# A change to a kernel

A Trainium2 kernel in raw Bass. Each change is traced through the code before it is run; then its result is given, and at the end why.

## The inputs

From the reference program:

~~~python
kernel_name = 'mk_seq_postln_d2_jaxref_r8_2be78f'
~~~

The reference program's inputs, by name, type and shape:

~~~text
L0_attn_x: float32 [1, 1024, 512]
L0_attn_A_log: float32 [512, 16]
L0_attn_D: float32 [512]
L0_attn_x_proj_w: float32 [48, 512]
L0_attn_dt_proj_w: float32 [512, 16]
L0_attn_dt_proj_b: float32 [512]
L0_ffn_W_gate: float16 [1792, 512]
L0_ffn_W_up: float16 [1792, 512]
L0_ffn_W_down: float16 [512, 1792]
L1_attn_wq: float32 [512, 512]
L1_attn_wk: float32 [512, 512]
L1_attn_wv: float32 [512, 512]
L1_attn_wo: float32 [512, 512]
L1_ffn_gate_qweight: int32 [64, 1376]
L1_ffn_gate_scales: float16 [4, 1376]
L1_ffn_gate_zeros: int32 [4, 172]
L1_ffn_up_qweight: int32 [64, 1376]
L1_ffn_up_scales: float16 [4, 1376]
L1_ffn_up_zeros: int32 [4, 172]
L1_ffn_down_qweight: int32 [172, 512]
L1_ffn_down_scales: float16 [11, 512]
L1_ffn_down_zeros: int32 [11, 64]
~~~

## The kernel

This version passes the check below. Parts that the changes do not touch are left out, as marked.

~~~python
import concourse.bass as bass
from concourse import mybir
from contextlib import ExitStack
P = 128
T = 1024
TT = T // P
D = 512
DC = D // P
NS = 16
DTR = 16
F0 = 1792
M0 = F0 // P
F1 = 1376
M1 = (F1 + P - 1) // P
TAIL = F1 - (M1 - 1) * P
NH = 32
HD = D // NH
NP = NH // 2
GH = 4
NG = NH // GH
HALF = 512
EPS = 1e-5
WS = 256.0
# ... lines 24 to 29 stand in the diff
    def __init__(self, eng, sem):
        self.eng, self.sem, self.at = eng, sem, 0
    def done(self, ins):
        ins.then_inc(self.sem, 1)
        self.at = self.at + 1
        self.eng.wait_ge(self.sem, self.at)
    def loop(self, i, per):
        self.base = self.at
        self.at = self.base + i * per
    def end(self, passes, per):
        self.at = self.base + passes * per
def build(nc, x_fm, a_log, d_skip, xw, dtw, wg0, wu0, wd0, wq, wk, wv, wo,
          w1_q, w1_s, w1_z, ident, fold, mask, cos, sin, shifts, out):
    f32, f16, bf16, i32, u8 = mybir.dt.float32, mybir.dt.float16, mybir.dt.bfloat16, mybir.dt.int32, mybir.dt.uint8
# ... lines 44 to 46 left out
    ds = bass.ds
    ctx = ExitStack()
    with ctx:
        arena = ctx.enter_context(nc.sbuf_tensor("arena", [P, 200 * 256], f32))
        def view(kb, cols, dt):
            size = 4 if dt in (f32, i32) else 2
            a = int(kb * 256)
            return arena[:, a:a + cols * size // 4].bitcast(dt) if dt != f32 else arena[:, a:a + cols]
        def small(name, shape, dt=f32):
            return ctx.enter_context(nc.sbuf_tensor(name, shape, dt))
        def sem(name):
            return ctx.enter_context(nc.semaphore(name))
        ps = ctx.enter_context(nc.psum_tensor("ps", [P, 8, HALF], f32))
# ... lines 60 to 72 stand in the diff
        dt_in = view(146, T, f32)
        e_, log_e, small_e = view(150, T, f32), view(194, T, f32), view(198, T, f16)
        wg0_sb = view(158, DC * F0, f16).rearrange("p (c m) -> p c m", c=DC)
        wu0_sb = view(172, DC * F0, f16).rearrange("p (c m) -> p c m", c=DC)
        wd0_sb = view(186, M0 * D, f16).rearrange("p (m d) -> p m d", m=M0)
        xtok = view(16, TT * D, f32).rearrange("p (i d) -> p i d", i=TT)
        xh = view(32, DC * T, f16).rearrange("p (c t) -> p c t", c=DC)
        xl = view(40, DC * T, f16).rearrange("p (c t) -> p c t", c=DC)
        hh = view(48, M0 * T, f16).rearrange("p (m t) -> p m t", m=M0)
        hl = view(76, M0 * T, f16).rearrange("p (m t) -> p m t", m=M0)
        sg = view(104, 2 * T, f32).rearrange("p (b t) -> p b t", b=2)
        h32 = view(112, 2 * T, f32).rearrange("p (b t) -> p b t", b=2)
        wraw = view(0, 2 * DC * D, f32).rearrange("p (b c d) -> p b c d", b=2, c=DC)
        wsp = view(120, 4 * 2 * DC * D, f16).rearrange("p (w s c d) -> p w s c d", w=4, s=2, c=DC)
        ident_sb = small("ident_sb", [P, P])
        fold_sb = small("fold_sb", [P, 2 * NS])
        alog_sb = small("alog_sb", [P, DC, NS])
        negA = small("negA", [P, DC, NS])
        dskip_sb = small("dskip_sb", [P, DC])
        series_sb = small("series_sb", [P, 1])
        square_sb = small("square_sb", [P, 1])
        xw_sb = small("xw_sb", [P, DC, 2 * NS + DTR])
        dtw_sb = small("dtw_sb", [2 * NS + DTR + 1, D])
# ... lines 96 to 101 left out
        tok_stack = view(0, 2 * NH * 64, f16).rearrange("p (w h d) -> p w h d", w=2, h=NH)
        rot_a = view(188, 2 * D, f32).rearrange("p (w h d) -> p w h d", w=2, h=NH)
        rot_b = view(192, 2 * D, f32).rearrange("p (w h d) -> p w h d", w=2, h=NH)
        q_st = view(48, NP * T, f16).rearrange("p (r t) -> p r t", r=NP)
        k_st = view(80, NP * T, f16).rearrange("p (r t) -> p r t", r=NP)
# ... lines 107 to 109 left out
        v_ring = [view(kb, TT * GH * 32, f32).rearrange("p (i a d) -> p i a d", i=TT, a=GH) for kb in (172, 176)]
        k_pad = [view(kb, GH * T, f16).rearrange("p (a t) -> p a t", a=GH) for kb in (112, 120)]
# ... lines 112 to 129 left out
        ld_tab, tables_made = sem("ld_tab"), sem("tables_made")
        q_proj, k_proj, v_proj = sem("q_proj"), sem("k_proj"), sem("v_proj")
        roped, rope_summed, stack_high, stack_low, stacks_set = (
            sem("roped"), sem("rope_summed"), sem("stack_high"), sem("stack_low"), sem("stacks_set"))
        q_turned, k_turned, q_kept, k_kept, v_kept = (
            sem("q_turned"), sem("k_turned"), sem("q_kept"), sem("k_kept"), sem("v_kept"))
        pads_zeroed, v_ones = sem("pads_zeroed"), sem("v_ones")
        k_first = [sem(f"k_first{i}") for i in range(TT)]
        k_padded = [[sem(f"k_padded{slot}_{half}") for half in range(2)] for slot in range(2)]
        v_ringed, ring_full, ring_read = sem("v_ringed"), sem("ring_full"), sem("ring_read")
        m_joined, m_negated, m_rows, r_made = sem("m_joined"), sem("m_negated"), sem("m_rows"), sem("r_made")
        st_full, exp_done, pv_step, o_kept = sem("st_full"), sem("exp_done"), sem("pv_step"), sem("o_kept")
        o_turned, oh_done, ol_done = sem("o_turned"), sem("oh_done"), sem("ol_done")
# ... lines 143 to 186 left out
        def group_order(side):
# ... lines 188 to 200 left out
            while main or side:
# ... lines 202 to 211 left out
                if s <= m + SIDE_FIRST:
                    step = side.pop(0)
                    cols = sum(x[2] for x in SEARCH[step[2]][2]) if step[0] == "search" else 0
                    pe_at = s + (cols * col if cols else 0.45)
                    dve.append(max(dve[-1], pe_at) + (0.4 if step[0] == "out" else 0.0) + 0.07 + (cols or HALF) * 1.04e-3)
                else:
                    step, cost, after = main.pop(0)
                    pe_at = m + cost
                    if after:
                        act.append(max(act[-1], pe_at) + after)
                        exps_of[step[1]] = act[-1]
                        if step[1] == TT // 2 - 1:
                            padded = pe_at + 3.0
                        if step[:2] == ("keys", 0) and step[2][-1] == GH - 1:
                            act[-1] += 0.9
                            kept = act[-1] + 0.2
                order.append(step)
            return order
        NB = 2 * DC + DC
        w_words = [view(kb, NB * P, i32) for kb in (156, 162)]
        w_scales = [view(kb, NB * P, f16) for kb in (168, 171)]
        w_zeros = [view(kb, NB * P // PACK, i32) for kb in (174, 175)]
        w_nib = view(182, NB * P, i32)
        w_full = view(80, NB * P, f32)
        z_nib = view(196, NB * P // 2, f16).bitcast(u8)
        o_half = view(198, D, f16)
        gu = [view(kb, 2 * 2 * DC * P, f16).rearrange("p (s b n) -> p s b n", s=2, b=2 * DC) for kb in (56, 60)]
        wd1 = view(124, 2 * M1 * D, f16).rearrange("p (s m d) -> p s m d", s=2, m=M1)
        h1h = view(102, M1 * T, f16).rearrange("p (m t) -> p m t", m=M1)
        h1l = view(32, M1 * T, f16).rearrange("p (m t) -> p m t", m=M1)
        sg1 = view(0, 2 * T, f32).rearrange("p (b t) -> p b t", b=2)
        h132 = view(8, 2 * T, f32).rearrange("p (b t) -> p b t", b=2)
        shift_sb = small("shift_sb", [P, 1], i32)
        ld_shift = sem("ld_shift")
        ld_w1 = [sem("ld_w1_0"), sem("ld_w1_1")]
        w1_nib, w1_full, w1_scaled, w1_high, w1_low = (
            sem("w1_nib"), sem("w1_full"), sem("w1_scaled"), sem("w1_high"), sem("w1_low"))
        gate1_done, up1_done, silu1_done, h1_done, h1h_done, h1l_done = (
            sem("gate1_done"), sem("up1_done"), sem("silu1_done"), sem("h1_done"), sem("h1h_done"), sem("h1l_done"))
        out_stored = [sem("out_stored0"), sem("out_stored1")]
        ld_xw, ld_small, ld_w0 = sem("ld_xw"), sem("ld_small"), sem("ld_w0")
        ld_x = [sem(f"ld_x{c}") for c in range(DC)]
        ld_wraw = [sem(f"ld_wraw{w}") for w in range(4)]
# ... lines 255 to 261 stand in the diff
        ln_in, ln_taken, var_done, sdev_done, x_normed = sem("ln_in"), sem("ln_taken"), sem("var_done"), sem("sdev_done"), sem("x_normed")
        x_turned, xh_done, xl_done = sem("x_turned"), sem("xh_done"), sem("xl_done")
        gate_done, up_done, silu_done, h_done, hh_done, hl_done = (
            sem("gate_done"), sem("up_done"), sem("silu_done"), sem("h_done"), sem("hh_done"), sem("hl_done"))
        w_high, w_low = sem("w_high"), sem("w_low")
        dve_own, act_own = sem("dve_own"), sem("act_own")
        block = ctx.enter_context(nc.Block())
        @block.sync
        def _(sp):
            sp.dma_start(xw_sb[:], xw.rearrange("(c p) r -> p c r", p=P)).then_inc(ld_xw, 16)
            for c in range(DC):
                sp.dma_start(xT[:, c, :], x_fm[c * P:(c + 1) * P, :]).then_inc(ld_x[c], 16)
            for dst, src in ((fold_sb[:], fold), (dtw_sb[2 * NS:, :], dtw), (dskip_sb[:], d_skip),
# ... lines 275 to 280 stand in the diff
            sp.wait_ge(ln_in, TT)
            for w, src in enumerate((wq, wk, wv, wo)):
                if w >= 2:
                    sp.wait_ge(w_low, w - 1)
                sp.dma_start(wraw[:, w % 2], src.rearrange("(c p) d -> p c d", p=P)).then_inc(ld_wraw[w], 16)
            for dst, src in ((cos_sb[:], cos.rearrange("(i p) d -> p i d", p=P)),
                             (sin_sb[:], sin.rearrange("(i p) d -> p i d", p=P)), (mask_sb[:], mask)):
                sp.dma_start(dst, src).then_inc(ld_tab, 16)
            def pad_keys(g, slot, half):
                at = slice(half * HALF, (half + 1) * HALF)
                for b in range(2):
                    sp.dma_start(k_pad[slot][64 * b:64 * b + 64, b::2, at],
                                 k_st[64 * b:64 * b + 64, ds(2 * g, 2), at]).then_inc(k_padded[slot][half], 16)
            def put_rows(g, use):
                sp.wait_ge(ring_read, use)
                for b in range(2):
                    for r in range(2):
                        sp.dma_start(q_st[64 * b + 48:64 * b + 49, ds(2 * g + r, 1), :],
                                     m_row[2 * r + b:2 * r + b + 1, :].unsqueeze(1)).then_inc(m_rows, 16)
            sp.wait_ge(pads_zeroed, 1)
            for i in range(TT):
                sp.wait_ge(k_kept, i + 1)
                at = slice(i * P, (i + 1) * P)
                for b in range(2):
                    sp.dma_start(k_pad[0][64 * b:64 * b + 64, b::2, at],
                                 k_st[64 * b:64 * b + 64, 0:2, at]).then_inc(k_first[i], 16)
            sp.wait_ge(pads_zeroed, 2)
            for half in range(2):
                pad_keys(1, 1, half)
            sp.wait_ge(q_kept, TT)
            put_rows(0, turned_at(side_steps(False, 0, True)))
            def sync_body(g, slot, first=False, ahead=True):
                if ahead:
                    sp.wait_ge(st_full, EXPS * g + TT // 2 * GH)
                    pad_keys(g + 2, slot, 0)
                put_rows(g + 1, ring_base(g) + turned_at(side_steps(not first, LEAD, ahead)))
                if ahead:
                    sp.wait_ge(st_full, EXPS * (g + 1))
                    pad_keys(g + 2, slot, 1)
            sync_body(0, 0, first=True)
            with sp.Fori(0, 2) as k:
# ... lines 322 to 325 left out
            sp.dma_start(shift_sb[:], shifts).then_inc(ld_shift, 16)
            def load_tile(m, slot):
                sp.dma_start(w_words[slot][:], w1_q[ds(m, 1)].rearrange("m r n -> (m r) n")).then_inc(ld_w1[slot], 16)
                sp.dma_start(w_scales[slot][:], w1_s[ds(m, 1), :].broadcast_to([P, NB * P])).then_inc(ld_w1[slot], 16)
                sp.dma_start(w_zeros[slot][:], w1_z[ds(m, 1), :].broadcast_to([P, NB * P // PACK])).then_inc(ld_w1[slot], 16)
            sp.wait_ge(v_ringed, NG)
            sp.wait_ge(pv_step, (NG - 1) * TT)
            load_tile(0, 0)
            load_tile(1, 1)
            with sp.Fori(1, M1 // 2) as k:
                for u in range(2):
                    sp.wait_ge(w1_nib, 2 * k + u - 1)
                    sp.wait_ge(w1_scaled, 2 * k + u - 1)
                    load_tile(2 * k + u, u)
            sp.wait_ge(w1_nib, M1 - 2)
            sp.wait_ge(w1_scaled, M1 - 2)
            load_tile(M1 - 1, 0)
            for t in range(TT):
                sp.wait_ge(x_normed, 3 * TT + t + 1)
                sp.dma_start(out[0, t * P:(t + 1) * P, :], xn[:, t % 2, :]).then_inc(out_stored[t % 2], 16)
            for u in range(2):
                sp.wait_ge(out_stored[u], 16 * TT // 2)
        @block.tensor
        def _(pe):
            pe.wait_ge(ld_xw, 16)
            for c in range(DC):
                pe.wait_ge(ld_x[c], 16)
                for h in range(2):
                    last = nc.tensor.matmul(banks(6 + h, 1)[0:2 * NS + DTR, :], xw_sb[:, c, :],
                                            xT[:, c, h * HALF:(h + 1) * HALF], start=(c == 0), stop=(c == DC - 1))
            last.then_inc(xp_done, 1)
            def dt_linear(c):
                for h in range(2):
# ... lines 359 to 411 stand in the diff
            def norm_stage(ln, make, turn=True, straight=False, between=None):
                def produce(t, u, first):
                    if not first:
                        pe.wait_ge(ln_taken if ln else x_normed, TT * max(ln - 1, 0) + t + 1 - len(LN_BANKS[ln]))
                    make(t, LN_BANKS[ln][t % 4] if ln == 0 else u).then_inc(ln_in, 1)
                def turn_tile(t, u, first):
                    pe.wait_ge(x_normed, TT * ln + t + 1)
                    if not first:
                        pe.wait_ge(xl_done, TT * ln + t - 1)
                    for c in range(DC):
                        last = nc.tensor.transpose(ps[:, 2 + u, c * P:(c + 1) * P], xn[:, u, c * P:(c + 1) * P], ident_sb[:])
                    last.then_inc(x_turned, 1)
# ... lines 424 to 429 left out
                if not straight:
                    with pe.Fori(2, TT // 2) as k:
# ... lines 432 to 440 left out
            def turn_residual(t, u):
                for c in range(DC):
                    last = nc.tensor.transpose(ps[:, u, c * P:(c + 1) * P], xT[:, c, t * P:(t + 1) * P], ident_sb[:])
                return last
            pe.wait_ge(y_taken, DC)
            def project(w, src_h, src_l, t, bank, signal):
                for c in range(DC):
                    for part, s in ((src_h, 0), (src_l, 0), (src_h, 1)):
                        last = nc.tensor.matmul(banks(bank, 1), part[:, c, ds(t * P, P)], wsp[:, w, s, c, :],
                                                start=(c == 0 and part is src_h and s == 0), stop=(c == DC - 1 and s == 1))
                return last.then_inc(signal, 1) if signal is not None else last
# ... lines 452 to 456 left out
            def gate_up0(m, u, halves=(0, 1), first=False):
                for w, bank, free, signal in ((wg0_sb, 4 - 4 * u, silu_done, gate_done), (wu0_sb, 6 - 4 * u, h_done, up_done)):
                    if not first:
                        pe.wait_ge(free, m - 1)
                    elif halves == (0,):
                        pe.wait_ge(x_normed, bank + 1)
                    for c in range(DC):
                        for part in (xh, xl):
                            for h in halves:
                                last = nc.tensor.matmul(banks(bank + h, 1), w[:, c, ds(m * P, P)],
                                                        part[:, c, h * HALF:(h + 1) * HALF],
                                                        start=(c == 0 and part is xh), stop=(c == DC - 1 and part is xl))
                    if halves != (0,):
                        last.then_inc(signal, 1)
# ... lines 471 to 481 left out
            def down0(t, u):
                for m in range(M0):
                    if isinstance(t, int) and t == 0 and m == M0 - 1:
                        pe.wait_ge(hl_done, M0)
                    for part in (hh, hl):
                        last = nc.tensor.matmul(banks(u, 1), part[:, m, ds(t * P, P)], wd0_sb[:, m, :],
# ... lines 488 to 495 left out
            def turn_stack(w, t):
                pe.wait_ge(stack_low, 2 * t + w + 1)
                for r in range(NP):
                    last = nc.tensor.transpose(turned[:, r * P:(r + 1) * P],
# ... lines 500 to 506 left out
            def search(g, slot, k, use, n):
                i, _, slices = SEARCH[k]
                bank = ring_slot(use, n)
                for a, key, w, col in slices:
                    dst = ps[:, bank, col:col + w]
                    diag = key + w == P * (i + 1)
                    last = nc.tensor.matmul(dst, q_st[:, ds(2 * g + a // 2, 1), i * P:(i + 1) * P].rearrange("p a t -> p (a t)"),
                                            k_pad[slot][:, a, key:key + w], start=True, stop=not diag)
                    if diag:
                        last = nc.tensor.matmul(dst[:, w - P:w], ident_b[:], mask_b[:], start=False, stop=True)
# ... lines 517 to 538 left out
            def turn_maxima(g, use, n):
                pe.wait_ge(m_negated, g + 1)
                bank = ring_slot(use, n)
                dst = ps[:, bank, :].bitcast(f16)
                for i in range(TT):
                    last = nc.tensor.transpose(dst[0:GH, i * P:(i + 1) * P], m_neg[:, i, :], ident_h[:])
                last.then_inc(ring_full, 1)
            def keys(g, slot, j, heads, e):
                w = T - P * j
                bank = 2 + 2 * (e % 2)
                if not (isinstance(g, int) and g == 0 and e < 2):
                    pe.wait_ge(exp_done, EXPS * g + e - 1)
                for b, a in enumerate(heads):
                    row = ds(2 * g + a // 2, 1)
                    for h in range(2 if w > HALF else 1):
                        lo, hi = h * HALF, min(w, (h + 1) * HALF)
                        dst = ps[:, bank + b + h, 0:hi - lo]
                        last = nc.tensor.matmul(dst, k_pad[slot][:, a, j * P:(j + 1) * P],
                                                q_st[:, row, j * P + lo:j * P + hi].rearrange("p a t -> p (a t)"),
                                                start=True, stop=(h == 1))
                        if h == 0:
                            last = nc.tensor.matmul(dst[:, 0:P], mask_b[:], ident_b[:], start=False, stop=True)
                last.then_inc(st_full, 1)
            def values(slot, j, k):
                pieces = value_pieces(j)
                bank, lo, hi, col = pieces[k]
                for a in range(GH):
                    last = nc.tensor.matmul(ps[32 * a:32 * a + 32, bank, lo:hi], v_ring[slot][:, j, a, :],
# ... lines 567 to 569 left out
            def turn_out(use, n, half):
                bank = ring_slot(use, n)
                for b in range(4):
                    i = 4 * half + b
                    last = nc.tensor.transpose(ps[:, bank, b * P:(b + 1) * P], o_raw[:, i * P:(i + 1) * P], ident_sb[:])
# ... lines 575 to 632 left out
            for t in range(TT):
                if t >= 4:
                    pe.wait_ge(ol_done, t - 3)
                for c in range(DC):
                    last = nc.tensor.transpose(ps[:, 4 + t % 4, c * P:(c + 1) * P], o_tok[:, t, c * P:(c + 1) * P], ident_sb[:])
                last.then_inc(o_turned, 1)
# ... lines 639 to 641 left out
            def gate_up1(m, u, halves=(0, 1), first=False):
                for w, bank, free, signal in ((0, 4 - 4 * u, silu1_done, gate1_done), (1, 6 - 4 * u, h1_done, up1_done)):
                    if not first:
                        pe.wait_ge(free, m - 1)
                    for c in range(DC):
                        for s, part in ((0, x3h), (0, x3l), (1, x3h)):
                            for h in halves:
                                last = nc.tensor.matmul(banks(bank + h, 1), gu[u][:, s, w * DC + c, :],
                                                        part[:, c, h * HALF:(h + 1) * HALF],
                                                        start=(c == 0 and s == 0 and part is x3h), stop=(c == DC - 1 and s == 1))
                    if halves != (0,):
                        last.then_inc(signal, 1)
# ... lines 654 to 663 left out
            with pe.Fori(1, M1 // 2) as k:
# ... lines 665 to 667 left out
            def down1(t, u):
                for m in range(M1):
                    if isinstance(t, int) and t == 0 and m == M1 - 1:
                        pe.wait_ge(h1l_done, M1)
                    for part, s in ((h1h, 0), (h1l, 0), (h1h, 1)):
                        last = nc.tensor.matmul(banks(u, 1), part[:, m, ds(t * P, P)], wd1[:, s, m, :],
                                                start=(m == 0 and part is h1h and s == 0), stop=(m == M1 - 1 and s == 1))
                return last
            pe.wait_ge(silu1_done, M1)
            pe.wait_ge(h1l_done, M1 - 1)
            norm_stage(3, down1, turn=False)
        @block.scalar
        def _(act):
            own = Tally(act, act_own)
            nc.scalar.preload_act_table_set("natural_log_exp_and_others")
            act.wait_ge(ld_small, 5 * 16)
            own.done(nc.scalar.activation(negA[:], alog_sb[:], ACT.Exp))
            nc.scalar.mul(negA[:], negA[:], -1.0).then_inc(negA_done, 1)
            act.wait_ge(negA_done, 1)
# ... lines 687 to 692 stand in the diff
                    if c:
                        act.wait_ge(dt_done, c)
                    nc.scalar.activation(e_[:], banks(DT_BANK[c], 2), ACT.Abs).then_inc(z_abs, 1)
# ... lines 696 to 724 stand in the diff
                    nc.scalar.copy(XH[ln][:, :, ds(t * P, P)], ps[:, 2 + u, :].rearrange("p (c t) -> p c t", c=DC)).then_inc(xh_done, 1)
                def root(t, u):
                    act.wait_ge(var_done, TT * ln + t + 1)
                    nc.scalar.activation(sdev[:, u:u + 1], vare[:, u:u + 1], ACT.Sqrt).then_inc(sdev_done, 1)
                root(0, 0)
                root(1, 1)
                with act.Fori(0, TT // 2 - 1) as k:
                    for u in range(2):
                        if turn:
                            high(2 * k + u, u)
                        root(2 * k + u + 2, u)
                if turn:
# ... lines 737 to 743 left out
            def ffn0(m, u, first):
# ... lines 745 to 747 left out
                nc.scalar.activation(sg[:, u, :], banks(4 - 4 * u, 2), ACT.Silu).then_inc(silu_done, 1)
                act.wait_ge(h_done, m + 1)
                nc.scalar.copy(hh[:, m, :], h32[:, u, :]).then_inc(hh_done, 1)
# ... lines 751 to 753 left out
            with act.Fori(2, M0 // 2) as k:
# ... lines 755 to 758 left out
            nc.scalar.copy(mask_b[:], mask_sb[:]).then_inc(tables_made, 1)
            nc.scalar.copy(ident_b[:], ident_sb[:]).then_inc(tables_made, 1)
            nc.scalar.copy(ident_h[:], ident_sb[:]).then_inc(tables_made, 1)
            nc.scalar.preload_act_table_set("natural_log_exp_and_others")
            def keep_queries(t):
                act.wait_ge(q_turned, t + 1)
                nc.scalar.copy(q_st[:, :, ds(t * P, P)], banks(6, 2).bitcast(f16).rearrange("p (r t) -> p r t", r=NP)).then_inc(q_kept, 1)
            def stack(t, first):
                for w in range(2):
# ... lines 768 to 771 left out
                    nc.scalar.copy(dst[:, :, 0:3:2, :] if w == 0 else dst,
                                   rot_a[:, w].unsqueeze(2).broadcast_to([P, NH, 2, HD])).then_inc(stack_high, 1)
                act.wait_ge(v_proj, t + 1)
                nc.scalar.mul(v_tok[:, t, :], banks(qkv_bank(t, 2), 1), 1.0 / WS).then_inc(v_kept, 1)
# ... lines 776 to 781 left out
            def keep_out(g, use):
                act.wait_ge(pv_step, TT * (g + 1))
                act.wait_ge(ring_read, use)
                nc.scalar.copy(o_raw[:], banks(6, 2)).then_inc(o_kept, 1)
            def body(g, first=False):
                e = 0
                for j in range(TT):
# ... lines 789 to 791 left out
                    for heads in exp_units(j):
                        act.wait_ge(st_full, EXPS * g + e + 1)
                        bank, a = 2 + 2 * (e % 2), heads[0]
# ... lines 795 to 798 left out
                        nc.scalar.activation(dst, src, ACT.Exp, scale=float(HD) ** -0.5).then_inc(exp_done, 1)
# ... lines 800 to 807 left out
            def high_out(t):
                act.wait_ge(o_turned, t + 1)
                nc.scalar.copy(oh[:, :, t * P:(t + 1) * P], ps[:, 4 + t % 4, :].rearrange("p (c t) -> p c t", c=DC)).then_inc(oh_done, 1)
# ... lines 811 to 821 left out
            def ffn1(m, u, first):
# ... lines 823 to 825 left out
                nc.scalar.activation(sg1[:, u, :], banks(4 - 4 * u, 2), ACT.Silu, scale=1.0 / WS).then_inc(silu1_done, 1)
                act.wait_ge(h1_done, m + 1)
                nc.scalar.copy(h1h[:, m, :], h132[:, u, :]).then_inc(h1h_done, 1)
# ... lines 829 to 839 left out
        def _(pool):
            for c in range(DC):
                def step(n, u, first):
                    i = n + NS * c
                    pool.wait_ge(scan_done, i + 1)
                    if c == 0:
                        pool.wait_ge(c_kept, n + 1)
                    if not first:
                        pool.wait_ge(y_added, i - 3)
                    nc.gpsimd.tensor_tensor(hC[u][:], hst[:, u % 2, :], c_all[:, n, :], ALU.mult).then_inc(hc_done, 1)
# ... lines 850 to 870 left out
            def stack(t):
                for w in range(2):
                    pool.wait_ge(roped, 2 * t + w + 1)
                    nc.gpsimd.tensor_tensor(rot_a[:, w], rot_a[:, w], rot_b[:, w], ALU.add).then_inc(rope_summed, 1)
                for w in range(2):
                    pool.wait_ge(stack_high, 2 * t + w + 1)
                    at = 16 if w == 0 else 32
                    nc.gpsimd.tensor_tensor(tok_stack[:, w, :, at:at + HD], rot_a[:, w], tok_stack[:, w, :, 0:HD],
                                            ALU.subtract).then_inc(stack_low, 1)
            with pool.Fori(0, TT) as t:
# ... lines 881 to 885 left out
            def ring_values(g, slot, first=False):
                if not first:
                    pool.wait_ge(pv_step, TT * (g - 1))
                nc.gpsimd.tensor_copy(v_ring[slot][:, :, :, 0:HD],
                                      v_tok[:, :, ds(g * GH * HD, GH * HD)].rearrange("p i (a d) -> p i a d", a=GH)).then_inc(v_ringed, 1)
            ring_values(0, 0, True)
            ring_values(1, 1, True)
            with pool.Fori(1, NG // 2) as k:
                for u in range(2):
                    ring_values(2 * k + u, u)
            for m in range(2):
                pool.wait_ge(w1_full, m + 1)
                nc.gpsimd.tensor_tensor(w_full[:], w_full[:], w_scales[m][:], ALU.mult).then_inc(w1_scaled, 1)
            keep(2)
            with pool.Fori(1, M1 // 2) as k:
                for u in range(2):
                    pool.wait_ge(w1_full, 2 * k + u + 1)
                    nc.gpsimd.tensor_tensor(w_full[:], w_full[:], w_scales[u][:], ALU.mult).then_inc(w1_scaled, 1)
            pool.wait_ge(w1_full, M1)
            nc.gpsimd.tensor_tensor(w_full[:], w_full[:], w_scales[0][:], ALU.mult).then_inc(w1_scaled, 1)
        @block.vector
# ... lines 907 to 913 stand in the diff
            nc.vector.memset(dt_in[2 * NS:4 * NS, :], 1.0).then_inc(consts_made, 1)
            own.done(nc.vector.memset(bc[:], 0.0))
# ... lines 916 to 927 stand in the diff
                elif part == 1:
# ... lines 929 to 971 stand in the diff
                    return banks(LN_BANKS[ln][t % len(LN_BANKS[ln])], 1)
                def take(t):
                    dve.wait_ge(ln_in, TT * ln + t + 1)
                    if scale is None:
                        return
                    dve.wait_ge(x_kept, TT * (ln - 1) + t + 1)
                    src = xtok[:, t, :]
                    if ln == 3:
                        nc.vector.tensor_scalar(o_half[:], bank(t), scale, None, ALU.mult).then_inc(ln_taken, 1)
                        dve.wait_ge(ln_taken, TT * (ln - 1) + t + 1)
                        own.done(nc.vector.tensor_tensor(src, src, o_half[:], ALU.add))
                    else:
                        nc.vector.scalar_tensor_tensor(src, bank(t), scale, src, ALU.mult, ALU.add).then_inc(ln_taken, 1)
                        dve.wait_ge(ln_taken, TT * (ln - 1) + t + 1)
                def stats(t):
                    return nc.vector.bn_stats(st6[:], bank(t) if scale is None else xtok[:, t, :])
                def variance(t, u):
                    own.done(nc.vector.bn_aggr(mv[:, u, :], st6[:]))
                    nc.vector.tensor_scalar(vare[:, u:u + 1], mv[:, u, 1:2], EPS, None, ALU.add).then_inc(var_done, 1)
                def root_taken(t, u):
                    dve.wait_ge(sdev_done, TT * ln + t + 1)
                    own.done(nc.vector.reciprocal(rstd[:], sdev[:, u:u + 1]))
                def normalise(t, u):
                    if ln == 3 and t >= 2:
                        dve.wait_ge(out_stored[u], 16 * (t // 2))
                    elif ln or t >= 2:
# ... lines 998 to 1000 left out
                    src = bank(t) if scale is None else xtok[:, t, :]
                    nc.vector.tensor_scalar(xn[:, u, :], src, mv[:, u, 0:1], rstd[:], ALU.subtract, ALU.mult).then_inc(x_normed, 1)
                def low(t, u):
                    dve.wait_ge(xh_done, TT * ln + t + 1)
                    nc.vector.tensor_tensor(XL[ln][:, :, ds(t * P, P)], ps[:, 2 + u, :].rearrange("p (c t) -> p c t", c=DC),
                                            XH[ln][:, :, ds(t * P, P)], ALU.subtract).then_inc(xl_done, 1)
                take(0)
                own.done(stats(0))
# ... lines 1009 to 1026 left out
            def weight_low(w):
                dve.wait_ge(w_high, w + 1)
                nc.vector.scalar_tensor_tensor(wsp[:, w, 1], wraw[:, w % 2], WS, wsp[:, w, 0], ALU.mult, ALU.subtract).then_inc(w_low, 1)
            def ffn0(m, u, first):
# ... lines 1031 to 1034 left out
                nc.vector.tensor_tensor(h32[:, u, :], sg[:, u, :], banks(6 - 4 * u, 2), ALU.mult).then_inc(h_done, 1)
                dve.wait_ge(hh_done, m + 1)
                nc.vector.tensor_tensor(hl[:, m, :], h32[:, u, :], hh[:, m, :], ALU.subtract).then_inc(hl_done, 1)
# ... lines 1038 to 1045 left out
            def rope(w, t):
# ... lines 1047 to 1054 left out
                nc.vector.tensor_tensor(rot_b[:, w, :, h2:HD], src[:, :, 0:h2], tab(sin_sb, h2, HD), ALU.mult).then_inc(roped, 1)
# ... lines 1056 to 1175 left out
def kernel(**inputs):
# ... lines 1177 to 1188 left out
    def tiles(kind, rows):
        per = P if kind != "zeros" else P // PACK
        at = np.zeros((M1, rows, 3 * DC, per), get["L1_ffn_gate_" + kind].dtype)
        for i, name in enumerate(("gate", "up")):
            a = get[f"L1_ffn_{name}_{kind}"].reshape(DC, rows, -1)
            for m in range(M1):
                part = a[:, :, m * per:(m + 1) * per]
                at[m, :, i * DC:(i + 1) * DC, :part.shape[2]] = part.transpose(1, 0, 2)
        a = get["L1_ffn_down_" + kind]
        for m in range(M1):
            part = a[m * rows:(m + 1) * rows]
# ... lines 1200 to 1222 left out
~~~

## The check

Each version is built for the chip and then run in the instruction-level simulator with its race detector on. The run must end, and the outputs must be finite and agree with the reference within bounds. A version can fail by a data race, a semaphore race, a deadlock, NaN or inf, wrong values, a read of memory that it has not written, or a refusal by the build. The simulator fills memory that was never written with NaN and refuses most reads of bytes that still belong to an earlier tile. The race detector takes semaphore waits and drains, with what follows from them, as order. Queue order serves between TensorE's matmuls and transposes, except in the row-tile case below; on another engine it does not order a compute instruction's write after an earlier compute instruction's read, whatever the distance. It also counts as data races, when nothing orders them, two engines on one PSUM bank and 32-partition quadrant, reads included; two matmuls from different row tiles of one tiling mode into one bank and quadrant; and two Pool instructions in which different Q7 cores both read or both write the same 16 partitions, the cores being counted from each operand's start partition. A wait on an engine's compute instruction covers its earlier compute instructions. Most reads of SBUF or PSUM bytes last written under another tensor's name are refused, padding included.

## Change 1, to the kernel above

~~~diff
--- before.py
+++ after.py
@@ -24,6 +24,8 @@
 PACK = 8
 SERIES = 2.0 ** -7
 DT_BANK = (4, 6, 4, 4)
+TURN_BANK = (2, 4, 4, 4)
+SUB = P // 2
 LN_BANKS = ((4, 5, 6, 7), (0, 1), (0, 1), (0, 1))
 LAG = 4
 class Tally:
@@ -60,13 +62,19 @@
         def banks(a, n):
             return ps[:, a:a + n, :].rearrange("p b n -> p (b n)")
         xT = view(0, DC * T, f32).rearrange("p (c t) -> p c t", c=DC)
-        dt_ = view(16, DC * T, f32).rearrange("p (c t) -> p c t", c=DC)
-        dtx = view(32, DC * T, f32).rearrange("p (c t) -> p c t", c=DC)
+        dt_ = view(16, 2 * T, f32).rearrange("p (c t) -> p c t", c=2)
+        dtx = view(32, T, f32)
+        dtx_tok = [view(kb, 2 * T, f16).rearrange("p (s q d) -> p s q d", s=2, q=TT) for kb in (36, 40)]
+        diag = [view(kb, 2 * TT * SUB, f16).rearrange("p (s q t) -> p s q t", s=2, q=TT)
+                for kb in (24, 26, 28, 30, 44, 46, 140, 142, 154, 172, 174, 176, 178, 180, 182, 184)]
+        b_tok = view(156, 2 * TT * NS, f16).rearrange("p (s q n) -> p s q n", s=2, q=TT)
+        ident64 = view(157, SUB, f16)
+        b_rows = view(128, T, f32)
         c_all = view(48, NS * T, f32).rearrange("p (n t) -> p n t", n=NS)
         dA = view(112, 2 * T, f32).rearrange("p (b t) -> p b t", b=2)
         hst = view(120, 2 * T, f32).rearrange("p (b t) -> p b t", b=2)
         hC = [view(kb, T, f32) for kb in (128, 132, 186, 190)]
-        sel = view(136, 2 * NS * P, bf16).rearrange("p (n m) -> p n m", n=2 * NS)
+        sel = view(136, NS * P, bf16).rearrange("p (n m) -> p n m", n=NS)
         bc = view(144, T, bf16)
         rest = view(108, T, f32)
         mid = view(104, T, bf16)
@@ -255,7 +263,12 @@
         sel_built, consts_made = sem("sel_built"), sem("consts_made")
         xp_done, bc_split, dtin_done, negA_done = sem("xp_done"), sem("bc_split"), sem("dtin_done"), sem("negA_done")
         dtl_done, z_abs, softlog, dt_done = sem("dtl_done"), sem("z_abs"), sem("softlog"), sem("dt_done")
-        b_bcast, c_bcast, c_kept = sem("b_bcast"), sem("c_bcast"), sem("c_kept")
+        c_bcast, c_kept = sem("c_bcast"), sem("c_kept")
+        b_kept, b_turned, b_high, diag_built, ident64_made = (
+            sem("b_kept"), sem("b_turned"), sem("b_high"), sem("diag_built"), sem("ident64_made"))
+        bc_taken = sem("bc_taken")
+        z_pos, dtx_done, dtx_turned, tok_high_done, tok_low_done = (
+            sem("z_pos"), sem("dtx_done"), sem("dtx_turned"), sem("tok_high_done"), sem("tok_low_done"))
         dA_done, dbx_done, scan_done, hc_done = sem("dA_done"), sem("dbx_done"), sem("scan_done"), sem("hc_done")
         y_added, y_taken = sem("y_added"), sem("y_taken")
         x_kept = sem("x_kept")
@@ -275,6 +288,7 @@
                              (alog_sb[:], a_log.rearrange("(c p) n -> p c n", p=P)), (ident_sb[:], ident)):
                 sp.dma_start(dst, src).then_inc(ld_small, 16)
             sp.dma_start(wg0_sb[:], wg0.rearrange("(c p) m -> p c m", p=P)).then_inc(ld_w0, 16)
+            sp.wait_ge(dbx_done, DC * NS)
             sp.dma_start(wu0_sb[:], wu0.rearrange("(c p) m -> p c m", p=P)).then_inc(ld_w0, 16)
             sp.wait_ge(y_added, DC * NS)
             sp.dma_start(wd0_sb[:], wd0.rearrange("(m p) d -> p m d", p=P)).then_inc(ld_w0, 16)
@@ -359,53 +373,72 @@
                     last = nc.tensor.matmul(banks(DT_BANK[c] + h, 1), dtw_sb[2 * NS:, c * P:(c + 1) * P],
                                             dt_in[2 * NS:2 * NS + DTR + 1, h * HALF:(h + 1) * HALF], start=True, stop=True)
                 last.then_inc(dtl_done, 1)
-            def bcast(row, bank, signal):
+            def bcast(n):
                 for h in range(2):
-                    last = nc.tensor.matmul(banks(bank + h, 1), sel[:, row, :], bc[:, h * HALF:(h + 1) * HALF],
+                    last = nc.tensor.matmul(banks(4 + h, 1), sel[:, n, :], bc[:, h * HALF:(h + 1) * HALF],
                                             start=True, stop=True)
-                last.then_inc(signal, 1)
+                last.then_inc(c_bcast, 1)
             def add_y(slot, start, stop):
                 for h in range(2):
                     last = nc.tensor.matmul(banks(6 + h, 1), ident_sb[:], hC[slot][:, h * HALF:(h + 1) * HALF],
                                             start=start, stop=stop)
                 last.then_inc(y_added, 1)
+            def turn_rows():
+                for q in range(TT):
+                    last = nc.tensor.transpose(ps[:, 0, q * NS:(q + 1) * NS], b_rows[0:NS, q * P:(q + 1) * P], ident_sb[0:NS, 0:NS])
+                last.then_inc(b_turned, 1)
+            def turn_dtx(c):
+                pe.wait_ge(dtx_done, c + 1)
+                for q in range(TT):
+                    last = nc.tensor.transpose(ps[:, TURN_BANK[c] + q // 4, (q % 4) * P:(q % 4 + 1) * P], dtx[:, q * P:(q + 1) * P], ident_sb[:])
+                last.then_inc(dtx_turned, 1)
+            def make_dbx(n, c):
+                i = n + NS * c
+                if i >= 2:
+                    pe.wait_ge(scan_done, i - 1)
+                if c == 0:
+                    pe.wait_ge(diag_built, n + 1)
+                if n == 0:
+                    pe.wait_ge(tok_low_done, c + 1)
+                for q in range(TT):
+                    for k, (s, e) in enumerate(((0, 0), (0, 1), (1, 0))):
+                        for r in range(2):
+                            rows = slice(SUB * r, SUB * r + SUB)
+                            last = nc.tensor.matmul(ps[:, 2 * (i % 2) + r, q * SUB:(q + 1) * SUB], dtx_tok[c % 2][rows, s, q, :],
+                                                    diag[n][rows, e, q, :], start=(k == 0), stop=(k == 2))
+                last.then_inc(dbx_done, 1)
             pe.wait_ge(dtin_done, 1)
             pe.wait_ge(ld_small, 5 * 16)
             dt_linear(0)
+            pe.wait_ge(b_kept, 1)
+            turn_rows()
             pe.wait_ge(bc_split, 1)
             dt_linear(1)
             pe.wait_ge(sel_built, 1)
+            pe.wait_ge(z_pos, 1)
+            bcast(0)
+            turn_dtx(0)
             for c in range(DC):
-                if c and c + 1 < DC:
-                    if c == 1:
-                        pe.wait_ge(c_kept, NS)
-                    else:
-                        pe.wait_ge(dt_done, c + 1)
-                    dt_linear(c + 1)
-                def step(n, u, lagged, start=False, stop=False, first=False):
+                for n in range(NS):
                     i = n + NS * c
-                    if not first:
-                        pe.wait_ge(scan_done, i - 1)
-                    bcast(n, 2 * (u % 2), b_bcast)
-                    if c == 0:
-                        if first and u == 0:
-                            pe.wait_ge(z_abs, 1)
-                            pe.wait_ge(dt_done, 1)
-                        else:
-                            pe.wait_ge(c_kept, n)
-                        bcast(n + NS, 4, c_bcast)
-                    if lagged:
+                    make_dbx(n, c)
+                    if c == 0 and n + 1 < NS:
+                        pe.wait_ge(c_kept, n + 1)
+                        bcast(n + 1)
+                    if 1 <= c < DC - 1 and n == 1:
+                        dt_linear(c + 1)
+                    if c + 1 < DC and n == (NS - 1 if c == 0 else 11):
+                        if c == 0:
+                            pe.wait_ge(c_kept, NS)
+                        turn_dtx(c + 1)
+                    if i >= LAG:
                         pe.wait_ge(hc_done, i - LAG + 1)
-                        if start and c:
-                            pe.wait_ge(y_taken, c)
-                        if start and c == 0:
-                            pe.wait_ge(dt_done, 2)
-                        add_y((u - LAG) % 4, start, stop)
-                for n in range(8):
-                    step(n, n % 4, c > 0 or n >= LAG, start=(n == LAG), stop=(n == LAG - 1), first=(c == 0 and n < 2))
-                with pe.Fori(2, NS // 4) as k:
-                    for u in range(4):
-                        step(4 * k + u, u, True)
+                        if n == LAG:
+                            if c:
+                                pe.wait_ge(y_taken, c)
+                            else:
+                                pe.wait_ge(z_pos, 2)
+                        add_y(i % 4, n == LAG, n == LAG - 1)
             for n in range(NS - LAG, NS):
                 pe.wait_ge(hc_done, (DC - 1) * NS + n + 1)
                 add_y(n % 4, False, n == NS - 1)
@@ -687,6 +720,9 @@
             act.wait_ge(xp_done, 1)
             act.wait_ge(consts_made, 4)
             nc.scalar.copy(dt_in[2 * NS:2 * NS + DTR, :], banks(6, 2)[2 * NS:2 * NS + DTR, :]).then_inc(dtin_done, 1)
+            act.wait_ge(bc_taken, 1)
+            nc.scalar.copy(b_rows[0:NS, :].rearrange("p (q r t) -> p r q t", q=TT, r=2),
+                           banks(6, 2)[0:NS, :].rearrange("p (r q t) -> p r q t", q=TT, r=2)).then_inc(b_kept, 1)
             def soft_log(c, part):
                 if part == 0:
                     act.wait_ge(dtl_done, c + 1)
@@ -696,29 +732,38 @@
                     act.wait_ge(z_abs, c + 1)
                     own.done(nc.scalar.activation(e_[:], e_[:], ACT.Exp, scale=-1.0))
                 elif part == 1:
-                    nc.scalar.activation(dt_[:, c, :], e_[:], ACT.Square, bias=square_sb[:], scale=3.0 ** -0.5).then_inc(softlog, 1)
+                    nc.scalar.activation(dt_[:, c % 2, :], e_[:], ACT.Square, bias=square_sb[:], scale=3.0 ** -0.5).then_inc(softlog, 1)
                     nc.scalar.activation(small_e[:], e_[:], ACT.Relu, bias=series_sb[:], scale=-1.0).then_inc(softlog, 1)
+                elif part == 2:
+                    nc.scalar.activation(log_e[:], e_[:], ACT.Ln, bias=1.0).then_inc(softlog, 1)
                 else:
-                    nc.scalar.activation(log_e[:], e_[:], ACT.Ln, bias=1.0).then_inc(softlog, 1)
-            for part in range(3):
+                    if c:
+                        act.wait_ge(dtx_turned, c)
+                    nc.scalar.activation(dtx[:], banks(DT_BANK[c], 2), ACT.Relu).then_inc(z_pos, 1)
+            def tok_high(c):
+                act.wait_ge(dtx_turned, c + 1)
+                nc.scalar.copy(dtx_tok[c % 2][:, 0].rearrange("p q d -> p (q d)"), banks(TURN_BANK[c], 2)).then_inc(tok_high_done, 1)
+            for part in range(4):
                 soft_log(0, part)
             for c in range(DC):
                 act.wait_ge(dt_done, c + 1)
-                def step(n, u, first):
+                def step(n):
                     i = n + NS * c
-                    if not (c == 0 and first):
+                    if i >= 2:
                         act.wait_ge(scan_done, i - 1)
-                    nc.scalar.activation(dA[:, u, :], dt_[:, c, :], ACT.Exp, scale=negA[:, c, ds(n, 1)]).then_inc(dA_done, 1)
+                    nc.scalar.activation(dA[:, i % 2, :], dt_[:, c % 2, :], ACT.Exp, scale=negA[:, c, n:n + 1]).then_inc(dA_done, 1)
                     if c == 0:
                         act.wait_ge(c_bcast, n + 1)
                         nc.scalar.copy(c_all[:, n, :], banks(4, 2)).then_inc(c_kept, 1)
-                for n in range(4):
-                    step(n, n % 2, n < 2)
-                    if n < 3 and c + 1 < DC:
-                        soft_log(c + 1, n)
-                with act.Fori(2, NS // 2) as k:
-                    for u in range(2):
-                        step(2 * k + u, u, False)
+                for n in range(NS):
+                    step(n)
+                    if c == 0 and n == 0:
+                        tok_high(0)
+                        soft_log(1, 3)
+                    if c + 1 < DC and 2 <= n < (5 if c == 0 else 6):
+                        soft_log(c + 1, (0, 1, 2)[n - 2] if c == 0 else (0, 3, 1, 2)[n - 2])
+                    if c + 1 < DC and n == (NS - 1 if c == 0 else 11):
+                        tok_high(c + 1)
             def norm_stage(ln, turn=True):
                 def high(t, u):
                     act.wait_ge(x_turned, TT * ln + t + 1)
@@ -907,7 +952,8 @@
         def _(dve):
             own = Tally(dve, dve_own)
             dve.wait_ge(ld_small, 5 * 16)
-            nc.vector.tensor_copy(sel[:], fold_sb[:].unsqueeze(2).broadcast_to([P, 2 * NS, P])).then_inc(sel_built, 1)
+            nc.vector.tensor_copy(sel[:], fold_sb[:, NS:].unsqueeze(2).broadcast_to([P, NS, P])).then_inc(sel_built, 1)
+            nc.vector.tensor_tensor(ident64[:], ident_sb[:, 0:SUB], ident_sb[:, SUB:P], ALU.add).then_inc(ident64_made, 1)
             nc.vector.tensor_scalar(dskip_sb[:], dskip_sb[:], 1.0, None, ALU.add).then_inc(consts_made, 1)
             nc.vector.memset(square_sb[:], -(3.0 ** 0.5) / 4).then_inc(consts_made, 1)
             nc.vector.memset(series_sb[:], SERIES).then_inc(consts_made, 1)
@@ -916,12 +962,25 @@
             dve.wait_ge(xp_done, 1)
             R = 2 * NS
             own.done(nc.vector.tensor_copy(bc[0:R, :], banks(6, 2)[0:R, :]))
-            own.done(nc.vector.tensor_tensor(rest[0:R, :], banks(6, 2)[0:R, :], bc[0:R, :], ALU.subtract))
+            nc.vector.tensor_tensor(rest[0:R, :], banks(6, 2)[0:R, :], bc[0:R, :], ALU.subtract).then_inc(bc_taken, 1)
+            dve.wait_ge(bc_taken, 1)
             own.done(nc.vector.tensor_copy(mid[0:R, :], rest[0:R, :]))
             own.done(nc.vector.tensor_copy(bc[R:2 * R, :], mid[0:R, :]))
             nc.vector.tensor_tensor(bc[2 * R:3 * R, :], rest[0:R, :], mid[0:R, :], ALU.subtract).then_inc(bc_split, 1)
+            dve.wait_ge(b_turned, 1)
+            b_src = ps[:, 0, 0:TT * NS].rearrange("p (q n) -> p q n", q=TT)
+            nc.vector.tensor_copy(b_tok[:, 0], b_src).then_inc(b_high, 1)
+            dve.wait_ge(b_high, 1)
+            nc.vector.tensor_tensor(b_tok[:, 1], b_src, b_tok[:, 0], ALU.subtract).then_inc(b_high, 1)
+            dve.wait_ge(b_high, 2)
+            dve.wait_ge(ident64_made, 1)
+            def build_diag(n):
+                mask64 = ident64[:].unsqueeze(1).broadcast_to([P, TT, SUB])
+                nc.vector.tensor_tensor(diag[n][:, 0], mask64, b_tok[:, 0, :, n:n + 1].broadcast_to([P, TT, SUB]), ALU.mult)
+                nc.vector.tensor_tensor(diag[n][:, 1], mask64, b_tok[:, 1, :, n:n + 1].broadcast_to([P, TT, SUB]),
+                                        ALU.mult).then_inc(diag_built, 1)
             def make_dt(c, part):
-                d = dt_[:, c, :]
+                d = dt_[:, c % 2, :]
                 if part == 0:
                     dve.wait_ge(softlog, 3 * c + 1)
                     own.done(nc.vector.scalar_tensor_tensor(d, d, 13.0 / 16, e_[:], ALU.add, ALU.mult))
@@ -929,43 +988,45 @@
                     dve.wait_ge(softlog, 3 * c + 3)
                     own.done(nc.vector.copy_predicated(log_e[:], small_e[:].bitcast(mybir.dt.uint16), d))
                 elif part == 2:
-                    dve.wait_ge(z_abs, c + 1)
-                    nc.vector.scalar_tensor_tensor(d, banks(DT_BANK[c], 2), 0.0, log_e[:], ALU.max, ALU.add).then_inc(dt_done, 1)
+                    dve.wait_ge(z_pos, c + 1)
+                    nc.vector.tensor_tensor(d, dtx[:], log_e[:], ALU.add).then_inc(dt_done, 1)
                 else:
                     dve.wait_ge(dt_done, c + 1)
-                    own.done(nc.vector.tensor_tensor(dtx[:, c, :], d, xT[:, c, :], ALU.mult))
-            def dbx(n, u, c):
-                i = n + NS * c
-                dve.wait_ge(b_bcast, i + 1)
-                nc.vector.tensor_tensor(banks(2 * (u % 2), 2), dtx[:, c, :], banks(2 * (u % 2), 2), ALU.mult).then_inc(dbx_done, 1)
-            def scan(n, u, c, first=False):
+                    nc.vector.tensor_tensor(dtx[:].rearrange("p (q r t) -> p r q t", q=TT, r=2), d.rearrange("p (r q t) -> p r q t", q=TT, r=2),
+                                            xT[:, c, :].rearrange("p (r q t) -> p r q t", q=TT, r=2), ALU.mult).then_inc(dtx_done, 1)
+            def tok_low(c):
+                dve.wait_ge(tok_high_done, c + 1)
+                nc.vector.tensor_tensor(dtx_tok[c % 2][:, 1].rearrange("p q d -> p (q d)"), banks(TURN_BANK[c], 2),
+                                        dtx_tok[c % 2][:, 0].rearrange("p q d -> p (q d)"), ALU.subtract).then_inc(tok_low_done, 1)
+            def scan(n, c):
                 i = n + NS * c
                 dve.wait_ge(dA_done, i + 1)
                 dve.wait_ge(dbx_done, i + 1)
-                if not first:
+                if i >= 2:
                     dve.wait_ge(hc_done, i - 1)
-                nc.vector.tensor_tensor_scan(hst[:, u % 2, :], dA[:, u % 2, :], banks(2 * (u % 2), 2), 0.0, ALU.mult, ALU.add).then_inc(scan_done, 1)
+                nc.vector.tensor_tensor_scan(hst[:, i % 2, :], dA[:, i % 2, :], banks(2 * (i % 2), 2), 0.0, ALU.mult, ALU.add).then_inc(scan_done, 1)
             def take_y(c):
                 dve.wait_ge(y_added, NS * (c + 1))
                 nc.vector.scalar_tensor_tensor(xT[:, c, :], xT[:, c, :], dskip_sb[:, c:c + 1], banks(6, 2),
                                                ALU.mult, ALU.add).then_inc(y_taken, 1)
+            build_diag(0)
+            build_diag(1)
             for part in range(4):
                 make_dt(0, part)
+            build_diag(2)
+            tok_low(0)
             dve.wait_ge(consts_made, 4)
             for c in range(DC):
-                for n in range(8):
-                    dbx(n, n % 4, c)
-                    scan(n, n % 4, c, c == 0 and n < 2)
+                for n in range(NS):
+                    if c + 1 < DC and n == (NS - 1 if c == 0 else 13):
+                        tok_low(c + 1)
+                    scan(n, c)
                     if c and n == 3:
                         take_y(c - 1)
-                    if c == 0 and 2 <= n < 6:
-                        make_dt(1, n - 2)
-                    elif n >= 4 and c and c + 1 < DC:
-                        make_dt(c + 1, n - 4)
-                with dve.Fori(2, NS // 4) as k:
-                    for u in range(4):
-                        dbx(4 * k + u, u, c)
-                        scan(4 * k + u, u, c)
+                    if c == 0 and n + 3 < NS:
+                        build_diag(n + 3)
+                    if c + 1 < DC and 6 <= n < 10:
+                        make_dt(c + 1, n - 6)
             take_y(DC - 1)
             def norm_stage(ln, scale, turn=True):
                 def bank(t):
~~~

### Trace

1. The diff, in order.
 - Constants `TURN_BANK=(2,4,4,4)` and `SUB=64`.
 - Views: `dt_` becomes two slots, `dtx` one. New are `dtx_tok`, sixteen `diag`, `b_tok`, `ident64`, `b_rows`; `sel` is halved.
 - Semaphores: `b_bcast` goes; `b_kept`, `b_turned`, `b_high`, `diag_built`, `ident64_made`, `bc_taken`, `z_pos`, `dtx_done`, `dtx_turned`, `tok_high_done` and `tok_low_done` arrive.
 - SP: the `wu0` load waits `dbx_done` 64.
 - PE: `turn_rows` (bank 0), `turn_dtx` (banks 2-3, then 4-5), `make_dbx` (banks 0-3); the loop is unrolled.
 - ACT: `b_rows` copy, part 3 of `soft_log`, `tok_high`.
 - DVE: `ident64`, B split, `build_diag`, `tok_low`; the product `dbx` goes.

2. Addresses, in KiB. `dt_` 16-24, diag 24-32, `dtx` 32-36, `dtx_tok` 36-44, diag 44-48, `c_all` 48-112, `dA` 112-120, `hst` 120-128, `hC` 128-136, `sel` 136-140, diag 140-144, `bc` 144-146, `dt_in` 146-150, `e_` 150-154, diag 154-156, `b_tok` 156-156.5, `ident64` 157-157.125, `wg0` 158-172, diag 172-186, `hC` 186-194. Each diag is 2*8*64*2 = 2048 bytes. `b_rows` (128-132) shares with `hC[0]`, and the seven late diags share with `wu0` (172-186).
 `b_rows` is read by `turn_rows`; `b_turned`, then DVE's scan, then `pool.wait_ge(scan_done, i + 1)` precede the write of `hC[0]`. `wu0` waits `dbx_done` 64, after the last diag read. Both close.

3. Is the index mapping right? `dtx` column q*128+r*64+t holds time r*512+q*64+t. Transposing block q puts that time on partition r*64+t. `b_rows` has the same order, so `b_tok[r*64+t, s, q, n]` is B at that time. `ident64[p,t]` is 1 where p%64==t. The product over the 64 rows of half r lands in bank r, column q*64+t, which is time r*512+q*64+t. That matches what the scan reads. Terms (0,0), (0,1), (1,0) keep high and low f16 parts; the low*low product is left out, about 2^-22 relative. `fold_sb[:, NS:]` keeps the C half, and `bcast(n)` indexes it from 0. Values hold.

4. Accumulation and row tiles in `make_dbx`. Halves r=0 and r=1 are different row tiles, at rows 0 and 64. Do they meet in one bank? The output is `ps[:, 2 * (i % 2) + r, ...]`, so r=0 uses banks 0 and 2, r=1 banks 1 and 3. Within a bank each 64-column group is finished before the next start. The Trainium skill's PSUM page says `first_mm` clears bits over the whole bank and not data, so a finished group survives. The operands are f16 [64,128] and [64,64]; legal.

5. Opening. DVE's `bc_taken` comes after both its reads of banks 6-7. ACT's `b_rows` copy waits it, and ACT's earlier `dt_in` read is of partitions 32-47, another quadrant than DVE's. PE waits `b_kept` 1 and `bc_split` 1 before `dt_linear(1)` writes banks 6-7. `turn_rows` writes bank 0; DVE reads it for `b_high`; `make_dbx(0,0)` waits `diag_built` 1, later on DVE. `mid` is formed after `dve.wait_ge(bc_taken, 1)`, so the removed `own.done` is replaced. `build_diag` has `b_high` 2 and `ident64_made` 1 ahead of it.

6. First trips, c=0. ACT ends `soft_log(0, 3)` with `z_pos` 1, after both its reads of banks 4-5. PE then does `bcast(0)` and `turn_dtx(0)`, which waits `dtx_done` 1. DVE makes `dtx` from softlog 3 and `z_pos` 1, builds diag 2, then waits in `tok_low(0)`. ACT step 0 needs `dt_done` 1 and `c_bcast` 1, both available, then `tok_high(0)` waits `dtx_turned` 1. `tok_low_done` 1 frees `make_dbx(0)`, and also covers the banks 2-3 read before `make_dbx(1)` overwrites them. No cycle. PE at n=3 needs `diag_built` 4, made after scan(0); it closes.

7. Part 3 runs before part 0 for c=1, so its `dtl_done` wait is not yet made. Is bank 6 written? ACT waited `dtx_turned` 1, and `dt_linear(1)` precedes `turn_dtx(0)` on PE, so the wait covers it. The overwrite of `dtx` is also after that turn.

8. Banks 6-7 at n=4. PE waits `z_pos` 2, but ACT still reads bank 6 for Abs in `soft_log(1, 0)` at n=2. Can the first `add_y` meet it? At n=4 PE also passes `pe.wait_ge(c_kept, n + 1)`, value 5, before `add_y`. The increment to 5 is ACT's step 4 copy, queued after that Abs. A wait on an engine's compute instruction covers its earlier compute instructions, so this is ordered.

9. End of c=0. PE n=15 waits `scan_done` 14, `diag_built` 16 (built at n=12), `c_kept` 16, then turns `dtx` 1 into banks 4-5; `dtx_done` 2 came at DVE n=9. ACT step 15 needs `scan_done` 14 and `c_bcast` 16, sent at PE n=14. DVE has finished scan 14 when it waits in `tok_low(1)`, so `tok_high(1)` arrives. No cycle.

10. Middle, c=1. `make_dbx` at i=16 waits `tok_low_done` 2, so `dt_linear(2)` at n=1 finds banks 4-5 free. ACT reads them at n=2 and 3; `turn_dtx(2)` at n=11 waits `dtx_done` 3, which follows `z_pos` 3 and the softlogs, so both ACT reads are done. `tok_high(2)` rewrites `dtx_tok[0]`; its `dtx_turned` 3 wait covers all PE reads of c=0. DVE's `tok_low(2)` comes at n=13, ACT's at 11; PE's scan needs at n=11 are met by scans 25 and earlier. c=2 is the same, and c=3 turns nothing.

11. Same-engine overwrites, which queue order does not cover. `dt_[0]` is rewritten by Square at c=1, n=4, after ACT read it for steps 0-15. Step i=20 waits `scan_done` 19, and those scans waited `dA_done`; ordered. DVE's part 3 overwrites `dtx` that part 2 read: `dve.wait_ge(dt_done, c + 1)`. `take_y` overwrites `xT[c]` read in part 3: `dtx_done`, PE, `y_added` give the path. `dA` and `hst` slots keep `scan_done` i-1 and `hc_done` i-1. `e_`, `log_e` and `small_e` keep the `dt_done` c wait of part 0.

12. `y` chain. At PE index i the add is of i-4, slot i%4, and the count becomes i-3. At 16c+3 it reaches 16c, which `take_y(c-1)` awaits after scan 16c+3; `y_taken` c is awaited at n=4. Pool's `y_added` i-3 is met. The tail adds 12-15, stopping at 15.

13. Legality. `make_dt` part 3 and the `b_rows` copy use three free dimensions, which a three-dimensional pattern holds. DVE takes at most one PSUM input in each new instruction. Transposes are fp32 into fp32 PSUM. Later users of 16-48 and 120-156 follow `y_taken` or `ln_in`, after all PE reads.

14. The riskiest new access is the first `add_y` over banks 6-7 beside ACT's late Abs, closed by `c_kept` 5. No fault was found, so a pass is the forecast; omitted lines and the check's numeric bounds leave some doubt.

Verdict before the run: it passes the check (chance of passing: 84 in 100).

### Result

The version passed the check. It also gave the right result on a Trainium2 chip.

## Why change 1 passed

A near version failed with a data race:

~~~text
PsumBankConflict: PSUM bank conflict (core 0): Activation READ(ps) and the earlier DVE READ(ps) both use PSUM bank 6, partitions 0-31, and nothing orders them: the earlier instruction is DVE instruction #8 and engine Activation is only synchronized with DVE instructions through #6.
Prior Instruction I-10311 : DVE TensorCopy wait:S[xp_done]>=1 out=[dt.bfloat16@arena_set+73728:[[102400, 32], [1, 1024]]] in=[dt.float32@ps_set+3072:[[4096, 32], [1, 1024]]]  update:S[dve_own]++1
Current Instruction I-8856 : ACT TensorCopy out=[dt.float32@arena_set+32768:[[51200, 16], [64, 2], [128, 8], [1, 64]]] in=[dt.float32@ps_set+3072:[[4096, 16], [1, 1024]]]  update:S[b_kept]++1
~~~

From that version to this one:

~~~diff
--- before.py
+++ after.py
@@ -267,4 +267,5 @@
         b_kept, b_turned, b_high, diag_built, ident64_made = (
             sem("b_kept"), sem("b_turned"), sem("b_high"), sem("diag_built"), sem("ident64_made"))
+        bc_taken = sem("bc_taken")
         z_pos, dtx_done, dtx_turned, tok_high_done, tok_low_done = (
             sem("z_pos"), sem("dtx_done"), sem("dtx_turned"), sem("tok_high_done"), sem("tok_low_done"))
@@ -720,4 +721,5 @@
             act.wait_ge(consts_made, 4)
             nc.scalar.copy(dt_in[2 * NS:2 * NS + DTR, :], banks(6, 2)[2 * NS:2 * NS + DTR, :]).then_inc(dtin_done, 1)
+            act.wait_ge(bc_taken, 1)
             nc.scalar.copy(b_rows[0:NS, :].rearrange("p (q r t) -> p r q t", q=TT, r=2),
                            banks(6, 2)[0:NS, :].rearrange("p (r q t) -> p r q t", q=TT, r=2)).then_inc(b_kept, 1)
@@ -961,5 +963,6 @@
             R = 2 * NS
             own.done(nc.vector.tensor_copy(bc[0:R, :], banks(6, 2)[0:R, :]))
-            own.done(nc.vector.tensor_tensor(rest[0:R, :], banks(6, 2)[0:R, :], bc[0:R, :], ALU.subtract))
+            nc.vector.tensor_tensor(rest[0:R, :], banks(6, 2)[0:R, :], bc[0:R, :], ALU.subtract).then_inc(bc_taken, 1)
+            dve.wait_ge(bc_taken, 1)
             own.done(nc.vector.tensor_copy(mid[0:R, :], rest[0:R, :]))
             own.done(nc.vector.tensor_copy(bc[R:2 * R, :], mid[0:R, :]))
~~~

The change adds a second reader of PSUM banks 6-7 on partitions 0-31. ACT's new copy into `b_rows` reads `banks(6, 2)[0:NS, :]`, partitions 0-15, while DVE reads `banks(6, 2)[0:R, :]`, partitions 0-31, once for `bc` and once for `rest`. Both engines start from `xp_done`, which orders them after the matmul but not against each other.

The lines that keep it right are `.then_inc(bc_taken, 1)` on the `rest` subtraction, DVE's second and last read of these rows, and `act.wait_ge(bc_taken, 1)` just before the copy. A wait on that instruction covers the earlier `bc` copy too.

The near version lacks this wait. Its message pairs DVE TensorCopy, the `bc` copy that increments `dve_own`, with the ACT TensorCopy that increments `b_kept`, on bank 6, partitions 0-31, "nothing orders them". Both are reads. The rule comes from the check, which counts two engines on one bank and 32-partition quadrant, reads included; the Trainium skill's PSUM page measures ScalarE-read against VectorE-read raising the collision as well.

Because `own.done` is gone from the subtraction, `dve.wait_ge(bc_taken, 1)` keeps the `mid` copy ordered after `rest`. ACT's earlier `dt_in` copy reads partitions 32-47, another quadrant.

The trace in hindsight. The forecast was right. Step 5 decided it: it names `bc_taken`, both DVE reads, ACT's wait and the other quadrant of the `dt_in` copy, which is the pair the near version's message reports. Step 14 ranks another place as riskiest, the first `add_y` beside ACT's Abs; its closing by `c_kept` 5 agrees with the code. The result settles the doubt over the check's numeric bounds for the B and `dtx` split. Step 13's remark on later users of the reused memory rests partly on left-out lines.

To carry over. When a change gives a second engine a read of a PSUM bank that another engine already reads, check that waits order it before or after each of those reads in the same 32-partition quadrant, even though neither writes.
